# A change to a kernel

A Trainium2 kernel in Tile for eight cores. Each change is traced through the code before it is run; then its result is given, and at the end why.

## The inputs

From the reference program:

~~~python
kernel_name = 'mk_xattn_ffn_d1_seqx_r8_e438d3'
~~~

The reference program's inputs, by name, type and shape, before any split over the cores:

~~~text
x: bfloat16 [64, 64, 128]
ctx_1024: bfloat16 [64, 64, 128]
mask_BxS2_ff1: bfloat16 [64, 64]
L0_xattn_Wq: bfloat16 [128, 128]
L0_xattn_bq: bfloat16 [128]
L0_xattn_Wk: bfloat16 [128, 128]
L0_xattn_bk: bfloat16 [128]
L0_xattn_Wv: bfloat16 [128, 128]
L0_xattn_bv: bfloat16 [128]
L0_xattn_Wo: bfloat16 [128, 128]
L0_xattn_bo: bfloat16 [128]
L0_ffn_gate_w: bfloat16 [128, 8]
L0_ffn_c_fc: bfloat16 [8, 128, 512]
L0_ffn_fc_bias: bfloat16 [8, 1, 512]
L0_ffn_c_proj: bfloat16 [8, 512, 128]
L0_ffn_proj_bias: bfloat16 [8, 1, 128]
~~~

## The kernel

This version passes the check below.

~~~python
import ml_dtypes
import numpy as np
import concourse.bass as bass
from concourse import mybir
BF = mybir.dt.bfloat16
F32 = mybir.dt.float32
U32 = mybir.dt.uint32
AF = mybir.ActivationFunctionType
AL = mybir.AluOpType
AX = mybir.AxisListType
GROUPS = [list(range(8))]
CAP = 1280.0
BIG = 1.0e30 * 8.0 ** 0.5
def input_shard_spec():
    ranks = ("core_a", "core_b", "hbm")
    return {
        "x": (ranks, None, None),
        "ctx_1024": (ranks, None, None),
        "mask_BxS2_ff1": (ranks, None),
    }
def _consts():
    p = np.arange(128)
    eye = np.eye(128)
    upper = (p[:, None] < p[None, :]).astype(np.float32)
    negi = -eye
    c = np.arange(64)
    blk = (((c[None, :] % 32) // 16 == c[None, :] // 32) & ((c[None, :] % 16) // 8 == p[:, None] // 64)).astype(np.float32)
    r = (p % 64)[:, None]
    j = np.arange(4)[None, :]
    head = np.where(r < 32, r // 8 == j, (r == 32) | (r - 33 == j)).astype(np.float32)
    iota = np.tile(np.arange(8)[None, :], (128, 1))
    tri = (p[:, None] < np.arange(8)[None, :]).astype(np.float32)
    table = np.concatenate([eye, head, iota, tri, negi, blk, upper], axis=1)
    return np.ascontiguousarray(table).astype(ml_dtypes.bfloat16)
def kernel(tc, ins, outs):
    nc = tc.nc
    V, S, T, P = nc.vector, nc.scalar, nc.tensor, nc.gpsimd
    x = ins["x"][:, :, :].flatten_outer_dims()
    ctx = ins["ctx_1024"][:, :, :].flatten_outer_dims()
    mask = ins["mask_BxS2_ff1"]
    out = outs[0][:, :, :].flatten_outer_dims()
    wq, wk, wv, wo = (ins["L0_xattn_W" + n] for n in "qkvo")
    bq, bk, bv, bo = (ins["L0_xattn_b" + n] for n in "qkvo")
    gw, cfc, fb = ins["L0_ffn_gate_w"], ins["L0_ffn_c_fc"], ins["L0_ffn_fc_bias"]
    cpj, pb = ins["L0_ffn_c_proj"], ins["L0_ffn_proj_bias"]
    table = nc.inline_tensor(_consts(), name="tbl")
    with (
        tc.sbuf_pool(name="sb", bufs=1) as sb,
        tc.psum_pool(name="psw", bufs=2) as psw,
        tc.psum_pool(name="psn", bufs=4) as psn,
        tc.manual_schedule(),
    ):
        warming = [0]
        def warmed(t, shape):
            n = shape[1] if len(shape) == 2 else 256
            flat = t[:] if len(shape) == 2 else t[:, 0:1].rearrange("p " + "abcd"[:len(shape) - 1].replace("", " ") + " -> p (" + "abcd"[:len(shape) - 1].replace("", " ") + ")")
            count, warming[0] = warming[0], 0
            keep_warm(flat, count)
            return t
        def W(name, shape=(128, 2, 512)):
            return warmed(psw.tile(list(shape), F32, name=name, tag="w"), shape)
        def N(name, shape=(128, 512), dt=F32):
            return warmed(psn.tile(list(shape), dt, name=name, tag="n"), shape)
        def B(name, shape, dt=BF):
            return sb.tile(list(shape), dt, name=name)
        ctxn = B("ctx_nat", [128, 4, 128])
        xs = B("xs", [128, 4, 128])
        K = B("consts", [128, 468])
        wks, wqs, wvs, wos = (B("w" + n, [128, 128]) for n in "kqvo")
        brow = B("brow", [1, 2, 128])
        augk, augq = B("augk", [128, 2, 2, 64]), B("augq", [128, 2, 2, 64])
        mrow, mrhs = B("mrow", [33, 512]), B("mrhs", [128, 512])
        gws, gwb = B("gw", [128, 8]), B("gwb", [128, 8])
        pbs = B("pb", [8, 128])
        w1 = B("w1", [128, 8, 512])
        w1b = B("w1b", [128, 8, 512])
        w1c = B("w1c", [128, 8, 512])
        w2 = B("w2", [128, 8, 4, 128])
        warm = B("warm", [128, 512])
        ones = B("ones", [128, 128])
        V.memset(ones[:], 1.0)
        V.memset(warm[:], 0.0)
        def pairs(dst, src):
            return dict(out=dst[:].rearrange("p (h s) d -> p h (s d)", h=2), in_=src.rearrange("(h p s) d -> p h (s d)", h=2, s=2))
        nc.sync.dma_start(**pairs(xs, x))
        S.dma_start(**pairs(ctxn, ctx))
        nc.sync.dma_start(out=wks[:], in_=wk[:, :])
        S.dma_start(out=K[:], in_=table[:, :])
        P.memset(augk[:], 0.0)
        P.memset(augq[:], 0.0)
        P.memset(augk[0:1, :, :, 33:37], 1.0)
        P.memset(augk[32:33, :, :, 32:33], 1.0)
        P.memset(augq[0:1, :, :, 32:33], 1.0)
        P.dma_start(out=mrow[32:33], in_=mask[:, :].flatten().unsqueeze(0))
        P.dma_start(out=augk[0:1, :, :, 0:32].rearrange("p a b c -> p (a b) c"), in_=bk[:].rearrange("(a b) -> a b", a=4).unsqueeze(0))
        P.dma_start(out=augq[0:1, :, :, 0:32].rearrange("p a b c -> p (a b) c"), in_=bq[:].rearrange("(a b) -> a b", a=4).unsqueeze(0))
        nc.sync.dma_start(out=wqs[:], in_=wq[:, :])
        S.preload_act_table_set("natural_log_exp_and_others")
        P.dma_start(out=brow[:, 0], in_=bv[:].unsqueeze(0))
        nc.sync.dma_start(out=wvs[:], in_=wv[:, :])
        nc.sync.dma_start(out=w1[:, 0:4], in_=cfc[0:4, :, :].rearrange("e d h -> d e h"))
        nc.sync.dma_start(out=w1b[:, 0:4], in_=cfc[0:4, 127, :].unsqueeze(0).to_broadcast([128, 4, 512]))
        nc.sync.dma_start(out=wos[:], in_=wo[:, :])
        nc.sync.dma_start(out=gws[:], in_=gw[:, :])
        nc.sync.dma_start(out=gwb[:], in_=gw[127, :].unsqueeze(0).to_broadcast([128, 8]))
        nc.sync.dma_start(out=brow[:, 1], in_=bo[:].unsqueeze(0))
        nc.sync.dma_start(out=w1[:, 4:8], in_=cfc[4:8, :, :].rearrange("e d h -> d e h"))
        nc.sync.dma_start(out=w1b[:, 4:8], in_=cfc[4:8, 127, :].unsqueeze(0).to_broadcast([128, 4, 512]))
        nc.sync.dma_start(out=w1c[127:128], in_=fb[:, :, :].rearrange("e o h -> o e h"))
        nc.sync.dma_start(out=pbs[:], in_=pb[:, 0, :])
        ident, hm, iota8 = K[:, 0:128], K[:, 128:132], K[:, 132:140]
        tri8, negi = K[:, 140:148], K[:, 148:276]
        blk, upper = K[:, 276:340], K[:, 340:468]
        onesf = B("onesf", [8, 128], F32)
        epst = B("eps", [128, 1], F32)
        mhalf = B("mhalf", [128, 2], F32)
        vb = B("vb", [128, 8, 4, 2, 32])
        xt = B("xt", [128, 4, 128])
        hmf = B("hmf", [128, 4], F32)
        selc = B("selc", [8, 1], F32)
        V.memset(epst[:], 1e-5)
        V.memset(mrhs[:], 0.0)
        V.memset(mrhs[0:1], 1.0)
        P.memset(vb[:], 0.0)
        mx = [[B(f"mx{h}{g}", [128, 2, 5]) for g in range(4)] for h in range(2)]
        for h in range(2):
            for g in range(4):
                P.memset(mx[h][g][:, :, 0:1], -1.0)
        P.memset(xt[:, :, 127:128], 1.0)
        P.memset(onesf[:], 1.0)
        P.memset(mhalf[:], -0.5)
        for q in range(4):
            nc.sync.dma_start(out=w2[:, 2 * q:2 * q + 2].rearrange("p e c d -> p (e c) d"),
                              in_=cpj[2 * q:2 * q + 2, :, :].rearrange("e (c p) d -> p (e c) d", p=128))
        pid = V.partition_id()
        def keep_warm(ap, n):
            if n and ap.shape[-1] > 512:
                ap = ap[:, 0:512]
            for _ in range(n):
                T.matmul(ap, warm[:, 0:128], warm[:, 0:ap.shape[-1]], start=True, stop=True)
        keep_warm(N("warm_ps")[:], 6)
        st = B("st", [128, 4, 6], F32)
        mv = B("mv", [128, 4, 2], F32)
        rs = B("rs", [128, 4], F32)
        lnv = B("lnv", [128, 4], F32)
        xh = B("xh", [128, 4, 128])
        ctxT = [B(f"ctxT{h}", [128, 256]) for h in range(2)]
        kT = [[B(f"kT{h}{q}", [128, 256]) for q in range(2)] for h in range(2)]
        Kx = [[B(f"Kx{h}{q}", [128, 4, 4, 64]) for q in range(2)] for h in range(2)]
        xT = [B(f"xT{h}", [128, 256]) for h in range(2)]
        qT = [[B(f"qT{h}{q}", [128, 4, 64]) for q in range(2)] for h in range(2)]
        hold = {}
        for t in range(4):
            V.bn_stats(st[:, t], xs[:, t])
        for t in range(4):
            V.bn_aggr(mv[:, t], st[:, t])
        def ctr(h):
            tp = hold["ctr", h] = N(f"ctxT_ps{h}", (128, 256), BF)
            for t in range(2):
                T.transpose(tp[:].rearrange("p (b s i) -> p b s i", b=4, s=2)[:, :, t], ctxn[:, 2 * h + t], ident)
        def ctx_out(h):
            S.activation(ctxT[h][:], hold["ctr", h][:], AF.Copy)
        def lnv_(h):
            S.activation(lnv[:], mv[:, :, 1], AF.Ln, bias=epst[:, 0:1])
        def rs_(h):
            S.activation(rs[:], lnv[:], AF.Exp, scale=-0.5)
        def hmf_(h):
            V.tensor_copy(hmf[:], hm)
        def mrhs_(h):
            V.tensor_scalar(mrhs[32:33].rearrange("p (b s i) -> p b i s", b=8, s=2), mrow[32:33].rearrange("p (b i s) -> p b i s", b=8, s=2),
                            1.0, BIG, op0=AL.subtract, op1=AL.mult)
        def xhat(t):
            V.tensor_scalar(xh[:, t], xs[:, t], mv[:, t, 0:1], rs[:, t:t + 1], op0=AL.subtract, op1=AL.mult)
        pend = {}
        def proj(pool, kind, h, q, aug, rhs, w, srcT, dst, warm_n=0):
            pp = pool(f"{kind}_ps{h}{q}", (128, 256))
            keep_warm(pp[:], warm_n)
            T.matmul(pp[:], aug, rhs, start=True, stop=False, skip_group_check=True)
            for gi in range(2):
                g = 2 * q + gi
                T.matmul(pp[64 * gi:64 * gi + 32], w[:, 32 * g:32 * g + 32], srcT[:], start=False, stop=True,
                         skip_group_check=True, tile_position=(0, 64 * gi))
            pend[kind, h, q] = (dst, pp)
        def kproj(h, q, pool, warm_n=0):
            proj(pool, "k", h, q, augk[:, q].rearrange("p a b -> p (a b)"), mrhs[:, 256 * h:256 * h + 256], wks, ctxT[h], kT[h][q][:], warm_n)
        def qproj(h, q, pool, warm_n=0):
            proj(pool, "q", h, q, augq[:, q].rearrange("p a b -> p (a b)"), ones[:, 0:1].to_broadcast([128, 256]), wqs, xT[h],
                 qT[h][q][:].rearrange("p a b -> p (a b)"), warm_n)
        def ev(kind, h, q):
            dst, pp = pend[kind, h, q]
            S.activation(dst, pp[:], AF.Copy)
        def kx(h, q):
            src = kT[h][q][:].rearrange("p (b k) -> p b k", b=4)
            for j in range(4):
                V.tensor_scalar(Kx[h][q][:, :, j], src, hmf[:, j:j + 1], None, op0=AL.mult)
        def xtr(h):
            tq = hold["xtr", h] = N(f"xT_ps{h}", (128, 256), BF)
            for t in range(2):
                T.transpose(tq[:].rearrange("p (b s i) -> p b s i", b=4, s=2)[:, :, t], xh[:, 2 * h + t], ident)
        def x_out(h):
            S.activation(xT[h][:], hold["xtr", h][:], AF.Copy)
        E = [[B(f"E{h}{g}", [128, 2, 2, 4, 64]) for g in range(2)] for h in range(2)]
        natt, mtt, sTt = {}, {}, {}
        def nat(h, q):
            for gi in range(2):
                natt[h, 2 * q + gi] = N(f"nat{h}{2 * q + gi}", (128, 2, 4, 64))
            for b4 in range(4):
                hf = slice(64 * (b4 % 2), 64 * (b4 % 2) + 64)
                for gi in range(2):
                    r = slice(64 * gi, 64 * gi + 64)
                    T.matmul(natt[h, 2 * q + gi][hf, b4 // 2], qT[h][q][r, b4], Kx[h][q][r, b4], start=b4 < 2, stop=b4 >= 2,
                             skip_group_check=True, tile_position=(64 * gi, 64 * (b4 % 2)))
        def vmax(h, g):
            V.reduce_max(mx[h][g][:, :, 1:5], natt[h, g][:], axis=AX.X)
        def mtr(h, q):
            mt = N(f"mt{h}{q}", (128, 256))
            for bp in range(2):
                for gi in range(2):
                    c = 64 * gi + 32
                    T.matmul(mt[c:c + 5, 128 * bp:128 * bp + 128], mx[h][2 * q + gi][:, bp], negi, start=bp == 0, stop=bp == 1,
                             skip_group_check=True, tile_position=(0, c))
            mtt[h, q] = mt
        def mev(h, q):
            mt = mtt[h, q]
            for gi in range(2):
                c = 64 * gi + 32
                S.activation(qT[h][q][c:c + 5].rearrange("p a b -> p (a b)"), mt[c:c + 5], AF.Copy)
        def score(h, q):
            sT = sTt[h, q] = W(f"sT{h}{q}", (128, 2, 2, 4, 64))
            for jj in range(2):
                for b4 in range(4):
                    for gi in range(2):
                        r = slice(64 * gi, 64 * gi + 64)
                        T.matmul(sT[:, gi, jj, b4], Kx[h][q][r, b4, 2 * jj:2 * jj + 2].rearrange("p a b -> p (a b)"), qT[h][q][r, b4],
                                 start=jj == 0 and b4 == 0, stop=jj == 1 and b4 == 3, skip_group_check=True, tile_position=(64 * gi, 0))
        def ex(h, q):
            sT = sTt[h, q]
            S.activation(E[h][q][:].rearrange("p a b c d -> p (a b c d)"), sT[:].rearrange("p a b c d -> p (a b c d)"), AF.Exp, scale=8.0 ** -0.5)
        cd = {}
        def ctxd(h, warm_n=0):
            o = cd[h] = N(f"cd{h}", (128, 2, 4, 64))
            keep_warm(o[:].rearrange("p a b c -> p (a b c)"), warm_n)
            gs = [(g, slice(32 * g, 32 * g + 32)) for g in range(4)]
            for jj in range(2):
                for g, rows in gs:
                    T.matmul(o[rows, 0], blk[:, 32 * jj:32 * jj + 32], E[h][g // 2][:, g % 2, jj], start=jj == 0, stop=False,
                             skip_group_check=True, tile_position=(0, 32 * g))
            for jj in range(2):
                for b4 in range(4):
                    for g, rows in gs:
                        T.matmul(o[rows, 1, b4], vb[:, 4 * h + b4, g, jj], E[h][g // 2][:, g % 2, jj, b4], start=False, stop=jj == 1 and b4 == 3,
                                 skip_group_check=True, tile_position=(0, 32 * g))
        lnD = [B(f"lnD{h}", [128, 256], F32) for h in range(2)]
        rD = [B(f"rD{h}", [128, 256], F32) for h in range(2)]
        def lnd(h):
            S.activation(lnD[h][:], cd[h][:, 0].rearrange("p a b -> p (a b)"), AF.Ln)
        def rdd(h):
            S.activation(rD[h][:], lnD[h][:], AF.Exp, scale=-1.0)
        bvc = B("bvc", [128, 1])
        def bvp_(h):
            bvp = hold["bvp"] = N("bv_ps", (128, 1))
            T.matmul(bvp[:], brow[:, 0], ones[0:1, 0:1], start=True, stop=True)
        def bvc_(h):
            V.tensor_copy(bvc[:], hold["bvp"][:])
        def vproj(h):
            vp = hold["v"] = W("v_ps", (128, 8, 128))
            for b in range(8):
                for r in range(2):
                    T.matmul(vp[64 * r:64 * r + 64, b], ctxT[b // 4][:, (b % 4) * 64:(b % 4) * 64 + 64], wvs[:], start=True, stop=True,
                             tile_position=(0, 64 * r))
        def vev(r):
            vpv = hold["v"][:].rearrange("p b (c j r d) -> p b c j r d", c=4, j=2, r=2)
            rows = slice(64 * r, 64 * r + 64)
            for j in range(2):
                dst = vb[rows, :, :, j, 16 * j + 8 * r:16 * j + 8 * r + 8]
                S.activation(dst, vpv[rows, :, :, j, r], AF.Copy)
        V.tensor_copy(selc[:], tri8[0:8, bass.ds(pid, 1)])
        x2 = B("x2", [128, 4, 128], F32)
        xtT = [B(f"xtT{h}", [128, 2, 128]) for h in range(2)]
        gwh, gwl = B("gwh", [128, 8]), B("gwl", [128, 8])
        gwf = B("gwf", [128, 8], F32)
        for e in range(8):
            P.tensor_tensor(w1c[0:127, e], w1[0:127, e], w1b[0:127, e], op=AL.subtract)
            if e == 1:
                P.tensor_tensor(gwf[:], gws[:], gwb[:], op=AL.subtract)
                P.tensor_copy(gwh[:], gwf[:])
                P.tensor_tensor(gwl[:], gwf[:], gwh[:], op=AL.subtract)
        mv2 = [B(f"mv2{h}", [128, 2, 2], F32) for h in range(2)]
        rs2 = [B(f"rs2{h}", [128, 2], F32) for h in range(2)]
        cT = [B(f"cT{h}", [128, 2, 128]) for h in range(2)]
        st2 = [B(f"st2{h}", [128, 2, 6], F32) for h in range(2)]
        ln2 = B("ln2", [128, 2], F32)
        ve = B("ve", [128, 2], F32)
        def ctn(h):
            V.tensor_tensor(cT[h][:].rearrange("p s (b i) -> p b s i", b=4), cd[h][:, 1].rearrange("p b (s i) -> p b s i", s=2),
                            rD[h][:].rearrange("p (b s i) -> p b s i", b=4, s=2), op=AL.mult)
        def aob(h):
            ao = hold["ao", h] = N(f"ao_ps{h}", (128, 2, 128))
            T.matmul(ao[:], ones[0:1, :], brow[:, 1].unsqueeze(1).to_broadcast([1, 2, 128]), start=True, stop=False, skip_group_check=True)
            for par in range(2):
                T.matmul(ao[:, par], bvc[:, 0:1].to_broadcast([128, 128]), wos[:], start=False, stop=False, skip_group_check=True)
        def aom(h):
            ao = hold["ao", h]
            for par in range(2):
                T.matmul(ao[:, par], cT[h][:, par], wos[:], start=False, stop=par == 1, skip_group_check=True)
        def res(h):
            V.tensor_tensor(x2[:, 2 * h:2 * h + 2], hold["ao", h][:], xs[:, 2 * h:2 * h + 2], op=AL.add)
        def sta(h):
            for par in range(2):
                V.bn_stats(st2[h][:, par], x2[:, 2 * h + par])
            for par in range(2):
                V.bn_aggr(mv2[h][:, par], st2[h][:, par])
            if h == 1:
                V.tensor_scalar(ve[:], mv2[h][:, :, 1], 1e-5, None, op0=AL.add)
        def rst(h):
            if h == 0:
                S.activation(ln2[:], mv2[h][:, :, 1], AF.Ln, bias=epst[:, 0:1])
                S.activation(rs2[h][:], ln2[:], AF.Exp, scale=-0.5)
            else:
                P.tensor_tensor(rs2[h][:], ve[:], mhalf[:], op=AL.pow)
        def xtn(h):
            for par in range(2):
                V.tensor_scalar(xt[:, 2 * h + par, 0:127], x2[:, 2 * h + par, 0:127], mv2[h][:, par, 0:1], rs2[h][:, par:par + 1],
                                op0=AL.subtract, op1=AL.mult)
        def ttr(h):
            t2 = hold["t2", h] = N(f"xtT_ps{h}", (128, 256), BF)
            for par in range(2):
                T.transpose(t2[:, par * 128:(par + 1) * 128], xt[:, 2 * h + par], ident)
        def xtT_out(h):
            V.tensor_copy(xtT[h][:].rearrange("p a b -> p (a b)"), hold["t2", h][:])
        def tab(h):
            S.preload_act_table_set("gelu_and_others")
        hq = lambda f, *a: (lambda n: f(int(n[0]), int(n[1]), *a))
        hh1 = lambda f: (lambda n: f(int(n or 0)))
        steps = dict(ctr=hh1(ctr), ctxT=hh1(ctx_out), lnv=hh1(lnv_), rs=hh1(rs_), hmf=hh1(hmf_), mrhs=hh1(mrhs_), xh=hh1(xhat), xtr=hh1(xtr), xT=hh1(x_out),
                     kpN=hq(kproj, N), kpW=hq(kproj, W), qpN=hq(qproj, N), qpW=hq(qproj, W),
                     kT=lambda n: ev("k", int(n[0]), int(n[1])), qT=lambda n: ev("q", int(n[0]), int(n[1])), kx=hq(kx), nat=hq(nat),
                     mxa=lambda n: vmax(int(n[0]), 2 * int(n[1])), mxb=lambda n: vmax(int(n[0]), 2 * int(n[1]) + 1),
                     mt=hq(mtr), mev=hq(mev), sc=hq(score), ex=hq(ex), v=hh1(vproj), vev=hh1(vev), cd=hh1(ctxd), lnD=hh1(lnd), rD=hh1(rdd),
                     bvp=hh1(bvp_), bvc=hh1(bvc_), cT=hh1(ctn), aob=hh1(aob), ao=hh1(aom), x=hh1(res), st=hh1(sta), rst=hh1(rst), xt=hh1(xtn),
                     tr=hh1(ttr), xtT=hh1(xtT_out), tab=hh1(tab))
        def run(text):
            for word in text.split():
                word, _, count = word.partition("*")
                kind, _, n = word.partition(".")
                warming[0] = int(count or 0)
                steps[kind](n)
        run("""ctr.0 lnv ctr.1 rs hmf mrhs ctxT.0 xh.0 ctxT.1 xh.1 kpN.00 xh.2 xh.3 xtr.0 kT.00 kpN.10 xT.0 kx.00 kpN.01 kT.10 qpN.00 kT.01 kx.10
            xtr.1 qT.00 xT.1 qpN.01 nat.00 kx.01 qT.01 v mxa.00 nat.01 mxb.00 vev.0 qpW.11 mxb.01 vev.1 mt.00*4 kpN.11 qT.11 mxa.01 mev.00 qpW.10 kT.11
            mt.01 qT.10 sc.00 kx.11 mev.01 nat.10 ex.00 sc.01 mxa.10 nat.11 ex.01 mxb.10 mxa.11 mt.10 cd.0 mxb.11 mev.10 mt.11 lnD.0 sc.10 rD.0 mev.11
            cT.0 ex.10 bvp bvc sc.11 aob.0 ao.0 ex.11 x.0 st.0 cd.1 rst.0 lnD.1 xt.0 rD.1 tab tr.0 cT.1 xtT.0 aob.1""")
        mx8 = B("mx8", [128, 4, 8], F32)
        ix8 = B("ix8", [128, 4, 8], U32)
        lg = [B(f"lg{h}", [128, 2, 8], F32) for h in range(2)]
        sel = [B(f"sel{h}", [128, 2, 2, 8]) for h in range(2)]
        idf = B("idf", [128, 4, 2], F32)
        pr = B("pr", [128, 4, 2], F32)
        dl = B("dl", [128, 4], F32)
        def router_mm(h):
            lp = N(f"lg_ps{h}", (128, 2, 8))
            for par in range(2):
                T.matmul(lp[:, par], xtT[h][:, par], gwh[:], start=True, stop=False)
                T.matmul(lp[:, par], xtT[h][:, par], gwl[:], start=False, stop=True)
            V.tensor_copy(lg[h][:], lp[:])
        def router(h):
            hs = slice(2 * h, 2 * h + 2)
            for par in range(2):
                V.max(mx8[:, 2 * h + par], lg[h][:, par])
            for par in range(2):
                V.max_index(ix8[:, 2 * h + par], mx8[:, 2 * h + par], lg[h][:, par])
            V.tensor_copy(idf[:, hs], ix8[:, hs, 0:2])
            V.tensor_tensor(sel[h][:], iota8.unsqueeze(1).unsqueeze(1).to_broadcast([128, 2, 2, 8]),
                            idf[:, hs].unsqueeze(3).to_broadcast([128, 2, 2, 8]), op=AL.is_equal)
            V.tensor_tensor(dl[:, hs], mx8[:, hs, 0], mx8[:, hs, 1], op=AL.subtract)
        cnts = B("cnts", [1, 16], F32)
        allc = B("allc", [8, 16], F32)
        pieces = [B("piece0", [128, 2, 128])]
        every = [B(f"every{h}", [128, 8, 256]) for h in range(2)]
        hh = [[B(f"h{h}{e}", [128, 4, 256]) for e in range(8)] for h in range(2)]
        def fc1(u, warm_n=0):
            h, e = u // 8, u % 8
            hp = W(f"hp{h}{e}", (128, 4, 256))
            keep_warm(hp[:, 0:2].rearrange("p a b -> p (a b)"), warm_n)
            for c in range(4):
                T.matmul(hp[:, c], w1c[:, e, c * 128:(c + 1) * 128], xtT[h][:].rearrange("p a b -> p (a b)"), start=True, stop=True)
            S.activation(hh[h][e][:].rearrange("p a b -> p (a b)"), hp[:].rearrange("p a b -> p (a b)"), AF.Gelu)
        def fc2(u):
            h, e = u // 8, u % 8
            yp = N(f"y{h}{e}", (128, 2, 128))
            for par in range(2):
                for c in range(4):
                    T.matmul(yp[:, par], hh[h][e][:, c, par * 128:(par + 1) * 128], w2[:, e, c], start=c == 0, stop=c == 3)
            return yp
        hl = [B(f"hl{par}", [128, 4, 128]) for par in range(2)]
        piece1 = [B(f"piece1{par}", [128, 128]) for par in range(2)]
        def fc1_last():
            for par in range(2):
                hp = N(f"hl_ps{par}", (128, 4, 128))
                for c in range(4):
                    T.matmul(hp[:, c], w1c[:, 7, c * 128:(c + 1) * 128], xtT[1][:, par], start=c == 0, stop=c == 3, skip_group_check=True)
                S.activation(hl[par][:].rearrange("p a b -> p (a b)"), hp[:].rearrange("p a b -> p (a b)"), AF.Gelu)
        acc = [B(f"acc{h}", [128, 2, 128], F32) for h in range(2)]
        cw = B("cw", [128, 4, 8], F32)
        ysb = {}
        def park(u, yp=None):
            yp = yp or fc2(u)
            ysb[u] = B(f"ysb{u}", [128, 2, 128])
            V.tensor_copy(ysb[u][:], yp[:])
        def comb(u, src, last):
            h, e = u // 8, u % 8
            for par in range(2):
                t = 2 * h + par
                dst = pieces[h][:, par] if last else acc[h][:, par]
                V.scalar_tensor_tensor(dst, src[:, par], cw[:, t, e:e + 1], acc[h][:, par], op0=AL.mult, op1=AL.add)
        def send(h):
            return cc.remote_dma_broadcast_einops(every[h][:], pieces[h][:].rearrange("p a b -> p (a b)"), remote_sem=sem_0, repeat="R p f -> S p R f")
        with tc.collective(replica_groups=GROUPS, shared_outs=[allc[:], every[0][:], every[1][:]], sems=3) as cc:
            sem_c, sem_0, sem_1 = cc.sems
            fc1(0)
            run("ao.1 x.1 st.1 rst.1")
            fc1(1)
            router_mm(0)
            router(0)
            keep_warm(N("warm2")[:], 2)
            fc1(2)
            y0 = fc2(0)
            fc1(3)
            run("xt.1 tr.1 xtT.1")
            park(0, y0)
            y1 = fc2(1)
            router_mm(1)
            router(1)
            park(1, y1)
            fc1(4)
            cps = N("cnt_ps", (1, 16))
            for t in range(4):
                T.matmul(cps[:], ones[:, 0:1], sel[t // 2][:, t % 2].rearrange("p a b -> p (a b)"), start=t == 0, stop=t == 3)
            V.tensor_copy(cnts[:], cps[:])
            inc = cc.remote_dma_broadcast_einops(allc[:], cnts[:], remote_sem=sem_c, repeat="R p f -> S (R p) f")
            th = B("th", [128, 4], F32)
            S.activation(th[:], dl[:], AF.Tanh, scale=0.5)
            V.tensor_scalar(pr[:, :, 0], th[:], 0.5, 0.5, op0=AL.mult, op1=AL.add)
            V.tensor_scalar(pr[:, :, 1], th[:], -0.5, 0.5, op0=AL.mult, op1=AL.add)
            for u in range(2, 4):
                park(u)
                fc1(u + 3)
            cc.wait_inc(sem_c, inc, acquire=[allc[:]])
            rp = N("rank_ps", (128, 4, 16))
            T.matmul(rp[:], selc[:].to_broadcast([8, 128]), allc[:].unsqueeze(1).to_broadcast([8, 4, 16]), start=True, stop=False, skip_group_check=True)
            T.matmul(rp[:, :, 8:16], onesf[:], allc[:, 0:8].unsqueeze(1).to_broadcast([8, 4, 8]), start=False, stop=False, skip_group_check=True)
            sf = [s[:].rearrange("p t k e -> p t (k e)") for s in sel]
            for h in range(2):
                for t in range(2 * h + 2):
                    T.matmul(rp[:, 2 * h:2 * h + 2], upper if t >= 2 * h else ones[:], sf[t // 2][:, t % 2].unsqueeze(1).to_broadcast([128, 2, 16]),
                             start=False, stop=False, skip_group_check=True)
                T.matmul(rp[:, 2 * h + 1], ident, sf[h][:, 0], start=False, stop=h == 1, skip_group_check=True)
            km = B("km", [128, 4, 16], F32)
            cwb = B("cwb", [128, 4, 8])
            for h in range(2):
                V.scalar_tensor_tensor(km[:, 2 * h:2 * h + 2], rp[:, 2 * h:2 * h + 2], CAP, sf[h], op0=AL.is_lt, op1=AL.mult)
            kmv = km[:].rearrange("p t (k e) -> p t k e", k=2)
            V.tensor_tensor(kmv, kmv, pr[:].unsqueeze(3).to_broadcast([128, 4, 2, 8]), op=AL.mult)
            V.tensor_tensor(cw[:], kmv[:, :, 0], kmv[:, :, 1], op=AL.add)
            V.tensor_copy(cwb[:], cw[:])
            dg = B("dg", [128, 4, 2, 128])
            def diag(e):
                for par in range(2):
                    V.tensor_scalar(dg[:, e, par], ident, cw[:, par, e:e + 1], None, op0=AL.mult)
            park(4)
            diag(0)
            diag(1)
            fc1(7)
            cwt = N("cwt_ps", (8, 4, 128), BF)
            for t in range(4):
                T.transpose(cwt[:, t], cwb[:, t], ident)
            cwT = B("cwT", [8, 4, 128])
            V.tensor_copy(cwT[:], cwt[:])
            park(5)
            diag(2)
            diag(3)
            fc1(8)
            park(6)
            fc1(9)
            park(7)
            fc1(10)
            bp_ = N("base_ps", (128, 2, 128))
            for t in range(2):
                T.matmul(bp_[:, t], cwT[:, 2 + t], pbs[:], start=True, stop=True)
            V.tensor_tensor(acc[1][:], bp_[:], x2[:, 2:4], op=AL.add)
            oc = N("out0_ps", (128, 2, 128))
            for par in range(2):
                T.matmul(oc[:, par], cwT[:, par], pbs[:], start=par == 0, stop=False, skip_group_check=True)
            def pecomb(e):
                for par in range(2):
                    T.matmul(oc[:, par], dg[:, e, par], ysb[e][:, par], start=False, stop=e == 3 and par == 1, skip_group_check=True)
            for e in range(4):
                pecomb(e)
            V.tensor_tensor(acc[0][:], oc[:], x2[:, 0:2], op=AL.add)
            for e in range(4, 8):
                comb(e, ysb[e], e == 7)
            inc0 = send(0)
            cc.wait_inc(sem_0, inc0, acquire=[every[0][:]])
            for u in range(8, 15):
                yp = fc2(u)
                if u + 3 < 15:
                    fc1(u + 3)
                elif u == 12:
                    fc1_last()
                comb(u, yp, False)
            inc = 0
            for par in range(2):
                yp = N(f"yl{par}", (128, 128))
                for c in range(4):
                    T.matmul(yp[:], hl[par][:, c], w2[:, 7, c], start=c == 0, stop=c == 3)
                V.scalar_tensor_tensor(piece1[par][:], yp[:], cw[:, 2 + par, 7:8], acc[1][:, par], op0=AL.mult, op1=AL.add)
                inc += cc.remote_dma_broadcast_einops(every[1][:, :, 128 * par:128 * par + 128], piece1[par][:], remote_sem=sem_1, repeat="R p f -> S p R f")
            cc.wait_inc(sem_1, inc, acquire=[every[1][:]])
        ov = out.rearrange("(r h p s) d -> p h r (s d)", r=8, p=128, h=2)
        for h in range(2):
            nc.sync.dma_start(out=ov[:, h], in_=every[h][:])
~~~

## The check

Each version is built for the chip and then run in the instruction-level simulator with its race detector on. The run must end, and the outputs must be finite and agree with the reference within bounds. A version can fail by a data race, a semaphore race, a deadlock, NaN or inf, wrong values, a read of memory that it has not written, or a refusal by the build. The simulator fills memory that was never written with NaN and refuses most reads of bytes that still belong to an earlier tile. Tile gives a tile its slot at its first write; tiles of one tag take their slots in the order in which the code first writes them, while other ready work may be reordered; a deadlock over slots is found when the kernel is built.

## Change 1, to the kernel above

~~~diff
--- before.py
+++ after.py
@@ -213,18 +213,26 @@
         def vmax(h, g):
             V.reduce_max(mx[h][g][:, :, 1:5], natt[h, g][:], axis=AX.X)
         def mtr(h, q):
-            mt = N(f"mt{h}{q}", (128, 256))
-            for bp in range(2):
-                for gi in range(2):
+            count, warming[0] = warming[0], 0
+            mt = N(f"mt{h}{q}", (128, 512))
+            for gi in range(2):
+                for bp in range(2):
                     c = 64 * gi + 32
                     T.matmul(mt[c:c + 5, 128 * bp:128 * bp + 128], mx[h][2 * q + gi][:, bp], negi, start=bp == 0, stop=bp == 1,
                              skip_group_check=True, tile_position=(0, c))
+                if gi == 0:
+                    for _ in range(count):
+                        T.matmul(mt[:, 256:512], warm[:, 0:128], warm[:, 0:256], start=False, stop=True, skip_group_check=True)
             mtt[h, q] = mt
         def mev(h, q):
             mt = mtt[h, q]
             for gi in range(2):
                 c = 64 * gi + 32
-                S.activation(qT[h][q][c:c + 5].rearrange("p a b -> p (a b)"), mt[c:c + 5], AF.Copy)
+                dst = qT[h][q][c:c + 5].rearrange("p a b -> p (a b)")
+                if h == 1 and q == 1:
+                    V.tensor_copy(dst, mt[c:c + 5, 0:256])
+                else:
+                    S.activation(dst, mt[c:c + 5, 0:256], AF.Copy)
         def score(h, q):
             sT = sTt[h, q] = W(f"sT{h}{q}", (128, 2, 2, 4, 64))
             for jj in range(2):
@@ -347,8 +355,8 @@
                 steps[kind](n)
         run("""ctr.0 lnv ctr.1 rs hmf mrhs ctxT.0 xh.0 ctxT.1 xh.1 kpN.00 xh.2 xh.3 xtr.0 kT.00 kpN.10 xT.0 kx.00 kpN.01 kT.10 qpN.00 kT.01 kx.10
             xtr.1 qT.00 xT.1 qpN.01 nat.00 kx.01 qT.01 v mxa.00 nat.01 mxb.00 vev.0 qpW.11 mxb.01 vev.1 mt.00*4 kpN.11 qT.11 mxa.01 mev.00 qpW.10 kT.11
-            mt.01 qT.10 sc.00 kx.11 mev.01 nat.10 ex.00 sc.01 mxa.10 nat.11 ex.01 mxb.10 mxa.11 mt.10 cd.0 mxb.11 mev.10 mt.11 lnD.0 sc.10 rD.0 mev.11
-            cT.0 ex.10 bvp bvc sc.11 aob.0 ao.0 ex.11 x.0 st.0 cd.1 rst.0 lnD.1 xt.0 rD.1 tab tr.0 cT.1 xtT.0 aob.1""")
+            mt.01 qT.10 sc.00 kx.11 mev.01 nat.10 ex.00 sc.01 mxa.10 nat.11 ex.01 mxb.10 mxa.11 mt.10*4 cd.0 mxb.11 mev.10 mt.11*1 bvp lnD.0 sc.10 bvc rD.0 mev.11
+            cT.0 ex.10 aob.0 sc.11 ao.0 ex.11 x.0 st.0 cd.1 rst.0 lnD.1 xt.0 rD.1 aob.1*4 tab tr.0 cT.1 xtT.0""")
         mx8 = B("mx8", [128, 4, 8], F32)
         ix8 = B("ix8", [128, 4, 8], U32)
         lg = [B(f"lg{h}", [128, 2, 8], F32) for h in range(2)]
@@ -416,12 +424,11 @@
             return cc.remote_dma_broadcast_einops(every[h][:], pieces[h][:].rearrange("p a b -> p (a b)"), remote_sem=sem_0, repeat="R p f -> S p R f")
         with tc.collective(replica_groups=GROUPS, shared_outs=[allc[:], every[0][:], every[1][:]], sems=3) as cc:
             sem_c, sem_0, sem_1 = cc.sems
-            fc1(0)
+            fc1(0, 1)
             run("ao.1 x.1 st.1 rst.1")
             fc1(1)
             router_mm(0)
             router(0)
-            keep_warm(N("warm2")[:], 2)
             fc1(2)
             y0 = fc2(0)
             fc1(3)
~~~

### Trace

1. Hunks in order.
 - `mtr`: the tile grows to `N(f"mt{h}{q}", (128, 512))`, tag "n". The loop becomes `gi` outside and `bp` inside. `count` is taken out of `warming[0]`, and `count` filler matmuls go into `mt[:, 256:512]` with `start=False` between gi 0 and gi 1.
 - `mev`: reads `mt[c:c + 5, 0:256]`; the pair h=1, q=1 moves to VectorE.
 - Run text: `mt.10*4`, `mt.11*1`, `bvp`, `bvc` and `aob.0` earlier, `aob.1*4` before `tab tr.0 cT.1`.
 - Collective: `fc1(0, 1)`; the `warm2` tile of tag "n" is removed.

2. Size of `mt`. 512 fp32 columns are 2048 bytes, exactly one bank. The old 256 columns were padded to a bank too, so tag "n" still holds 4 banks and tag "w" 2 x 2 banks, 8 in all. No space fault.

3. Counter. `count, warming[0] = warming[0], 0` runs before `N(...)`, so `warmed` sees 0 and calls `keep_warm(flat, 0)`. No `start=True` filler precedes the real matmuls any more. Counts: mt.00 has 4, mt.01 has 0, mt.10 has 4, mt.11 has 1.

4. Do the real `mt` results survive the new order? For gi=0, c=32: bp=0 writes `mt[32:37, 0:128]` with `start=True`, clearing the bits of quadrant 1 over the whole bank. bp=1 writes `mt[32:37, 128:256]` with `start=False`, finds clear bits and overwrites. The filler touches columns 256 to 511 only. For gi=1, c=96: `start=bp == 0` clears quadrant 3, including bits the filler set there, and bp=1 overwrites columns 128 to 255. The rows and columns read by `mev` (32:37 and 96:101, 0:256) are right.

5. What does the filler meet in columns 256 to 511? `T.matmul(mt[:, 256:512], warm[:, 0:128], warm[:, 0:256], start=False, ...)` covers all 128 partitions. When it runs, only quadrant 1 has been cleared by this tile, through gi=0. Quadrants 0, 2 and 3 have had no `start=True` in this tile. The Trainium skill's PSUM page says that a matmul without `first_mm` adds where the bit is set and overwrites where it is clear, and that the bits belong to physical PSUM.

6. Who left those bits? Order of tag "n" around mt.00: `qp01, nat00, nat01, nat02, nat03, mt00`. With four slots, mt00 takes the place of nat00, shape `(128, 2, 4, 64)` fp32, 512 columns. `nat` writes `[hf, b4 // 2]` for b4 0 to 3, both halves of the partitions and both 256-column halves, so all bits are set in all quadrants. For mt.10 the order is `nat10, nat11, nat12, nat13, mt10`, so the previous tile is nat10. For mt.11 (`nat12, nat13, mt10, cd0, mt11`) it is nat12, also fully written. A different choice of free slot finds another `nat` or projection tile.

7. Consequence. In quadrants 0, 2 and 3 the first filler adds 0 to bytes that mt has not written and that still hold the scores of nat00. An add reads its destination: this is a read of an earlier tile's bytes. Arithmetically it is harmless, 0 plus a finite value in columns nobody evacuates. The check, however, follows the written-bits and refuses a read of bytes belonging to an earlier tile. Should the slot's old content count as unwritten NaN, the add would produce NaN in columns that are not read.

8. Does the passing code contain such an add? `proj`, `aob`, `rp` and `oc` begin with a full-partition `start=True`; `nat`, `score` and `ctxd` start in every quadrant they write before any `start=False`. So this is the first accumulate onto a region its own tile never opened. The printed lines do not show whether the simulator counts the accumulate's implicit read; the doubt remains.

9. `mev` on VectorE. `V.tensor_copy(dst, mt[c:c + 5, 0:256])`: fp32 PSUM in, bf16 SBUF out, one input, start partitions 32 and 96 on both sides, 256 elements on both sides. Legal. `qT[1][1]` rows 32:37 are read by nat.11 earlier in the text and by sc.11 later; Tile orders both. A bank conflict between the gi=0 evacuation and PE is closed by same-bank serialisation within one tensor.

10. Slots of tag "n" after the reorder: `mt10, cd0, mt11, bvp, ao0, cd1, ao1, xtT_ps0, lg_ps0, y00, xtT_ps1, y01, lg_ps1, cnt_ps`. Each against the tile four earlier:
 - bvp needs nat13, released by mxb.11, earlier.
 - ao0 needs mt10, released by mev.10.
 - cd0, four before cd1, is released by lnD.0 and cT.0.
 - ao1 needs mt11, released by mev.11.
 - bvp, four before xtT_ps0, is released by bvc.
 - lg_ps0 needs ao0, released by x.0.
 - y00 needs cd1, released by lnD.1 and cT.1.
 - ao1, four before xtT_ps1, is released by x.1.
 - xtT_ps0, four before y01, is released by xtT.0.
 - lg_ps1 needs lg_ps0, and y00, four before cnt_ps, is parked before it.
 Every release stands earlier in the text, so there is no slot cycle, and losing `warm2` causes none.

11. `aob.1*4`. `N("ao_ps1", (128, 2, 128))` makes `flat` from `t[:, 0:1]`, 128 columns; four `start=True` zero matmuls follow, then aob's own full `start=True` over 256 columns. `bvc` is written by `bvc_` before aob.0. Closed by that order. The sum is finished by ao.1 after cT.1.

12. `fc1(0, 1)`: `hp[:, 0:2]` is 512 columns, the first bank, written with `start=True` before each real chunk's own `start=True`. Overwritten cleanly. No semaphore or collective line is altered.

13. Weighing. Outputs look arithmetically unchanged, and slots, engines and orders hold. One place stands open: the `start=False` filler in `mtr`, first met in mt.00 on its first filler, adds onto quadrants 0, 2 and 3 whose set bits and bytes come from nat00. That is met on every schedule. The forecast is a refused stale read there; if the simulator does not count an accumulate as a read, the version passes, since columns 256:512 are never evacuated.

Verdict before the run: it reads memory that it has not written, or goes out of bounds (chance of passing: 42 in 100).

### Result

The version read memory that it had not written, or went out of bounds.

~~~text
concourse.bass_interp.WorkerFailure: Worker process crashed during simulation: 1 (exit code 1), 2 (exit code 1), 3 (exit code 1), 4 (exit code 1), 5 (exit code 1), 6 (exit code 1), 7 (exit code 1), 8 (exit code 1)
Worker 1 raised RuntimeError: Attempt to read data for psum tensor mt00_372 (id: 17) accessed memory that's potentially conflicting with
- nat00_319 (line 63, id: 11)
~~~

## Trying a fix

Steps 5 to 7 found it: `mt00` (id 17), placed over `nat00` (id 11, its `line 63` being the tile line in `N`), is read by the `start=False` filler's add in unopened quadrants. The filler must overwrite; `start=True` supplies that for every `mt`.

~~~diff
--- before.py
+++ after.py
@@ -223,5 +223,5 @@
                 if gi == 0:
                     for _ in range(count):
-                        T.matmul(mt[:, 256:512], warm[:, 0:128], warm[:, 0:256], start=False, stop=True, skip_group_check=True)
+                        T.matmul(mt[:, 256:512], warm[:, 0:128], warm[:, 0:256], start=True, stop=True, skip_group_check=True)
             mtt[h, q] = mt
         def mev(h, q):
~~~

Each filler now overwrites columns 256 to 511 and adds to nothing. It clears the bits of gi=0's finished columns but keeps their data, as `fc1` does between two chunks of one bank. For gi=1, bp=0 reopens quadrant 3 and bp=1 overwrites. Sizes and slots stay. The remaining risk is a later fault hidden by the first, in the moved `aob.1` or the VectorE `mev`; their slot releases and orders appear sound. Chance of passing: 88 in 100.

The patched version passed the check.

The run confirms that a filler opening its own columns passes, and that no second fault lay behind it; the patched version was not run on a chip. This is a cure: the add onto old bytes is gone. It gives up nothing of the change, keeping every filler, its place between gi 0 and gi 1 and all counts. No other place needed mending. The moved `aob.1` and the VectorE `mev` were not tested alone.

## Why change 1 failed

The deciding rule is on the Trainium skill's PSUM page: a start clears written-bits per bank × quadrant, and a matmul without one adds where the bit is set. The result adds that the check counts such an add as a read. Before the change, `warmed` issued the four fillers of `mt.00` through `keep_warm` with `start=True`, ahead of the real matmuls; `mt.10` and `mt.11` had none. On a chip the zeros added to columns 256 to 511 would not reach `mev`, which reads `0:256`.

The trace in hindsight. Steps 5 to 7 decided it: the filler's `start=False`, the quadrants not opened by `mt`, and the earlier owner of the slot. The slot orders of steps 6 and 10 and the counts 4, 0, 4 and 1 of step 3 recompute correctly. The doubt left in steps 8 and 13, whether the simulator counts an accumulate's implicit read, was about the checker; the result settles it: it does. The alternative of step 7, NaN from an unwritten slot, did not come up, since the bytes belong to an earlier tile. The VectorE `mev`, the moved `bvp` and `aob.1` and the dropped `warm2` stand unchanged in the patched version.

To carry over. When a matmul, filler or not, writes a PSUM tile with `start=False`, check for every quadrant and column it writes that the same tile has already cleared the bits there; a start in one quadrant does not open the others, even if nobody reads the result.
